# A change to a kernel

A Trainium2 kernel in Tile. Each change is traced through the code before it is run; then its result is given, and at the end why.

## The inputs

From the reference program:

~~~python
kernel_name = 'mk_conv_seq_d1_conv_nchw512_10f044'
def setup_inputs(seed: int = 0):
    np.random.seed(seed)
    _w = jnp.asarray
    def _rec_inputs():
        import jax
        import jax.numpy as jnp
        _gk = jax.random.key(seed)
        x = 7.22e-05 + 1 * jax.random.normal(jax.random.fold_in(_gk, 1), (16, 512, 32, 32), jnp.float32)
        return x
    x = _rec_inputs()
    def _L0_conv_setup():
        import jax, jax.numpy as jnp
        import numpy as np
        NUM_HEADS = 4
        NUM_GROUPS = 8
        EPS = 1e-05
        key = jax.random.key(seed)
        ks = jax.random.split(key, 4)
        b, c, h, w = (16, 512, 32, 32)
        x = jax.random.normal(ks[0], (b, c, h, w), dtype=jnp.float32)
        norm_gamma = jnp.ones((c,), dtype=jnp.float32)
        norm_beta = jnp.zeros((c,), dtype=jnp.float32)
        qkv_w = jax.random.normal(ks[1], (3 * c, c), dtype=jnp.float32) * c ** (-0.5)
        qkv_b = jnp.zeros((3 * c,), dtype=jnp.float32)
        proj_w = jax.random.normal(ks[2], (c, c), dtype=jnp.float32) * c ** (-0.5)
        proj_b = jnp.zeros((c,), dtype=jnp.float32)
        return {'x': x, 'norm_gamma': norm_gamma, 'norm_beta': norm_beta, 'qkv_w': qkv_w, 'qkv_b': qkv_b, 'proj_w': proj_w, 'proj_b': proj_b}
    _L0_conv_all = _L0_conv_setup()
    _L0_conv_in = {k: v for k, v in _L0_conv_all.items() if k in ('norm_gamma', 'norm_beta', 'qkv_w', 'qkv_b', 'proj_w', 'proj_b', )}
    del _L0_conv_all
    return {
        "x": x,
        "L0_conv_norm_gamma": _L0_conv_in["norm_gamma"],
        "L0_conv_norm_beta": _L0_conv_in["norm_beta"],
        "L0_conv_qkv_w": _L0_conv_in["qkv_w"],
        "L0_conv_qkv_b": _L0_conv_in["qkv_b"],
        "L0_conv_proj_w": _L0_conv_in["proj_w"],
        "L0_conv_proj_b": _L0_conv_in["proj_b"],
    }
~~~

## The kernel

This version passes the check below. Parts that the changes do not touch are left out, as marked.

~~~python
import math
from contextlib import ExitStack
import concourse.bass as bass
import concourse.tile as tile
from concourse import mybir
from concourse.bass import ds, ts
from concourse.masks import make_identity
from concourse._compat import with_exitstack
F32 = mybir.dt.float32
I32 = mybir.dt.int32
AF = mybir.ActivationFunctionType
ALU = mybir.AluOpType
AX = mybir.AxisListType
P = 128
HEADS = 4
GROUPS = 8
EPS = 1e-5
BLK = 32
# ... lines 19 to 25 stand in the diff
        nc = self.nc
        st = self.gn.tile([P, self.n // HALF, 6], F32, tag="st", name="st")
        for h in range(self.n // HALF):
            nc.vector.bn_stats(st[:, h, :], x[:, ts(h, HALF)])
        nc.vector.bn_aggr(mv[:, c, :], st.rearrange("p h s -> p (h s)"))
    def group(self, mv):
# ... lines 32 to 38 stand in the diff
        d = gn.tile([P, k], F32, tag="d", name="d")
        nc.vector.tensor_sub(d, mean, mu)
        d2 = gn.tile([P, k], F32, tag="d2", name="d2")
# ... lines 42 to 51 stand in the diff
        nc.vector.tensor_mul(sc, rstd, self.gamma)
        return mu, sc
    def apply(self, xn, x, mu, sc, c, on_scalar):
        nc, beta = self.nc, self.beta[:, c : c + 1]
        nc.vector.tensor_scalar(
            xn, x, mu[:, c : c + 1], sc[:, c : c + 1], ALU.subtract, ALU.mult
        )
        if on_scalar:
            nc.scalar.activation(xn, xn, AF.Identity, bias=beta)
        else:
            nc.vector.tensor_scalar(xn, xn, beta, None, ALU.add)
@with_exitstack
def attention_block(
    ctx: ExitStack,
    tc: tile.TileContext,
    x: bass.AP,
    gamma: bass.AP,
    beta: bass.AP,
    qkv_wT: bass.AP,
    qk_b: bass.AP,
    v_b: bass.AP,
    proj_wT: bass.AP,
    proj_b: bass.AP,
    out: bass.AP,
):
    nc = tc.nc
    B, C, N = x.shape
    NCC = C // P
    NH2 = N // HALF
    NB = N // P
    GC = C // GROUPS
    SCALE = 1.0 / math.sqrt(C // HEADS)
    assert C // HEADS == P and P % GC == 0 and GC % 32 == 0 and NCC == 4 and NH2 == 2
    dims = (B, C, N, NCC, NH2, NB, GC, SCALE)
    const = ctx.enter_context(tc.tile_pool(name="const", bufs=1))
    avg = const.tile([P, P], F32, name="avg")
    neghalf = const.tile([P, NCC], F32, name="neghalf")
    gamma_sb = const.tile([P, NCC], F32, name="gamma_sb")
    beta_sb = const.tile([P, NCC], F32, name="beta_sb")
    qkb_sb = const.tile([P, 2 * NCC], F32, name="qkb_sb")
    vb_sb = const.tile([P, NCC], F32, name="vb_sb")
    projb_sb = const.tile([P, NCC], F32, name="projb_sb")
    flag = const.tile([1, 1], I32, name="flag")
    consts = (avg, neghalf, gamma_sb, beta_sb, qkb_sb, vb_sb, projb_sb)
    sources = (gamma, beta, qkv_wT, qk_b, v_b, proj_wT, proj_b)
    with ExitStack() as fast:
        fast_path(fast, tc, x, sources, out, consts, flag, dims)
    redo = nc.values_load(flag[0:1, 0:1], min_val=0, max_val=1,
                          skip_runtime_bounds_check_because="a comparison's result: 0 or 1")
    with tc.If(redo > 0):
        with ExitStack() as general:
            general_path(general, tc, x, sources, out, consts, dims)
FACTORS = {
# ... lines 105 to 149 stand in the diff
            xs[b, c] = xpool.tile([P, N], F32, tag="x", name=f"x_{b}_{c}")
# ... lines 151 to 195 stand in the diff
            for r in range(2) for h in range(2)
        }
        b["t1"] = b["b12"]
        for n in ("t2", "t3", "t4"):
            b[n] = [
                tpool.tile([P, HALF], F32, tag=f"{prefix}{n}{k}", name=f"{prefix}{n}{k}")
# ... lines 202 to 335 stand in the diff
    def scores(s):
        b, h, j = where(s)
        sc = ps_s.tile([P, N], F32, tag="s", name=f"s_{s}")
        for half in range(NH2):
            nc.tensor.matmul(
                sc[:, ts(half, HALF)], ks[b, h][:, ts(j, P)], qs[b, h][:, ts(half, HALF)],
                start=True, stop=True,
            )
        ps[s] = ppool.tile([P, N], F32, tag="p", name=f"p_{s}")
        nc.scalar.activation(ps[s], sc, AF.Exp, scale=SCALE)
        if j == 1:
            tot[b, h] = lpool.tile([P, N], F32, tag="tot", name=f"tot_{b}_{h}")
            nc.vector.tensor_add(tot[b, h], ps[s - 1], ps[s])
        elif j > 1:
            nc.vector.tensor_add(tot[b, h], tot[b, h], ps[s])
    def denominators(b, h):
        t = tot.pop((b, h))
        tt = lpool.tile([P, N // BLK, BLK], F32, tag="tt", name=f"tt_{b}_{h}")
        nc.vector.transpose(tt.rearrange("p c m -> p (c m)"), t)
        part = lpool.tile([P, N // BLK], F32, tag="part", name=f"part_{b}_{h}")
        nc.vector.tensor_reduce(part, tt, AX.X, ALU.add)
        l = lpool.tile([BLK, 4, BLK], F32, tag="l", name=f"l_{b}_{h}")
        nc.vector.tensor_add(l[:, 0, :], part[ts(0, BLK), :], part[ts(1, BLK), :])
        nc.vector.tensor_add(l[:, 1, :], part[ts(2, BLK), :], part[ts(3, BLK), :])
        nc.vector.tensor_add(l[:, 2, :], l[:, 0, :], l[:, 1, :])
        nc.vector.transpose(l[:, 3, :], l[:, 2, :])
        r = lpool.tile([BLK, BLK], F32, tag="r", bufs=2, name=f"r_{b}_{h}")
        nc.vector.reciprocal(r, l[:, 3, :])
        row = dpool.tile([1, N], F32, tag="row", name=f"row_{b}_{h}")
        nc.sync.dma_start(row.rearrange("o (c i) -> (o c) i", i=BLK), r)
        rinv[b, h] = lpool.tile([P, N], F32, tag="rinv", name=f"rinv_{b}_{h}")
        nc.sync.dma_start(rinv[b, h], row.to_broadcast((P, N)))
        worst = lpool.tile([BLK, BLK], F32, tag="worst", name=f"worst_{b}_{h}")
        i = b * HEADS + h
        nc.vector.scalar_tensor_tensor(
            worst, l[:, 3, :], 1.0, r, ALU.mult, ALU.max, accum_out=spans[:, i : i + 1]
        )
    def weighted_sum(s):
        b, h, j = where(s)
        p = ps.pop(s)
        if j == 0:
            po[b, h] = ps_o.tile([P, N], F32, tag="o", name=f"po_{b}_{h}")
        for half in range(NH2):
            nc.tensor.matmul(
                po[b, h][:, ts(half, HALF)], vs[b, h // 2][:, h % 2, j, :], p[:, ts(half, HALF)],
                start=(j == 0), stop=(j == NB - 1),
# ... lines 382 to 442 stand in the diff
        if s < steps:
            b, h, j = where(s)
            if j == 0:
                plan = plan_head(b, h)
# ... lines 447 to 454 stand in the diff
            weighted_sum(s - 1)
    total = gn.tile([BLK, 1], F32, tag="total", name="total")
    nc.vector.tensor_reduce(total, spans, AX.X, ALU.add)
    most = ps_s.tile([P, N], F32, tag="s", name="most")
    nc.tensor.matmul(most[:1, :1], total, ones, start=True, stop=True)
# ... lines 460 to 469 stand in the diff
    qkv_wT, proj_wT = sources[2], sources[5]
    avg, neghalf, gamma_sb, beta_sb, qkb_sb, vb_sb, projb_sb = consts
    pool = ctx.enter_context(tc.tile_pool(name="g_one", bufs=1))
    work = ctx.enter_context(tc.tile_pool(name="g_two", bufs=2))
    ps_s = ctx.enter_context(tc.tile_pool(name="g_ps_s", bufs=2, space=bass.MemoryType.PSUM))
    ps_t = ctx.enter_context(tc.tile_pool(name="g_ps_t", bufs=2, space=bass.MemoryType.PSUM))
    ps_a = ctx.enter_context(tc.tile_pool(name="g_ps_a", bufs=2, space=bass.MemoryType.PSUM))
    ident = pool.tile([P, P], F32, name="ident")
    make_identity(nc, ident)
    wqkv = [pool.tile([P, 3 * C], F32, name=f"gw_{c}") for c in range(NCC)]
    wproj = [pool.tile([P, C], F32, name=f"gwp_{c}") for c in range(NCC)]
    for c in range(NCC):
        nc.sync.dma_start(wqkv[c], qkv_wT[ts(c, P), :])
        nc.sync.dma_start(wproj[c], proj_wT[ts(c, P), :])
    norm = Norm(nc, work, ps_a, avg, neghalf, gamma_sb, beta_sb, NCC, N)
    def product(lhs, rhs):
        acc = ps_a.tile([P, HALF], F32, tag="acc", name="g_acc")
        for c in range(NCC):
            nc.tensor.matmul(acc, lhs(c), rhs(c), start=(c == 0), stop=(c == NCC - 1))
        return acc
    with tc.For_i(0, B, 1) as b:
        xs = [pool.tile([P, N], F32, name=f"gx_{c}") for c in range(NCC)]
        xn = [pool.tile([P, N], F32, name=f"gxn_{c}") for c in range(NCC)]
        vs = [pool.tile([P, C], F32, name=f"gv_{j}") for j in range(NB)]
        q = [pool.tile([P, N], F32, name=f"gq_{w}") for w in range(2)]
        o = [pool.tile([P, N], F32, name=f"go_{h}") for h in range(HEADS)]
        mv = work.tile([P, NCC, 2], F32, tag="mv", name="g_mv")
        for c in range(NCC):
            nc.sync.dma_start(xs[c], x[ds(b, 1), ts(c, P), :].rearrange("b p n -> (b p) n"))
            norm.chunk(mv, xs[c], c)
        mu, sc = norm.group(mv)
        for c in range(NCC):
            norm.apply(xn[c], xs[c], mu, sc, c, False)
        for j in range(NB):
            acc = product(lambda c: xn[c][:, ts(j, P)], lambda c: wqkv[c][:, 2 * C : 3 * C])
            nc.scalar.copy(vs[j], acc)
        for h in range(HEADS):
            for w in range(2):
                i = w * HEADS + h
                for half in range(NH2):
                    acc = product(
                        lambda c: wqkv[c][:, ts(i, P)], lambda c: xn[c][:, ts(half, HALF)]
                    )
                    nc.scalar.activation(
                        q[w][:, ts(half, HALF)], acc, AF.Identity, bias=qkb_sb[:, i : i + 1]
                    )
            for qb in range(NB):
                s = ps_s.tile([P, N], F32, tag="s", name="g_s")
                for half in range(NH2):
                    nc.tensor.matmul(
                        s[:, ts(half, HALF)], q[0][:, ts(qb, P)], q[1][:, ts(half, HALF)],
                        start=True, stop=True,
                    )
                nmax = work.tile([P, 1], F32, tag="nmax", name="g_nmax")
                nc.vector.tensor_reduce(nmax, s, AX.X, ALU.max, negate=True)
                nc.vector.tensor_scalar_mul(nmax, nmax, SCALE)
                p = work.tile([P, N], F32, tag="p", name="g_p")
                l = work.tile([P, 1], F32, tag="l", name="g_l")
                nc.scalar.activation(p, s, AF.Exp, bias=nmax, scale=SCALE, accum_out=l)
                rinv = work.tile([P, 1], F32, tag="rinv", name="g_rinv")
                nc.vector.reciprocal(rinv, l)
                nc.vector.tensor_scalar_mul(p, p, rinv)
                pT = work.tile([P, NB, P], F32, tag="pT", name="g_pT")
                for g in range(NB // 4):
                    t = ps_t.tile([P, 4, P], F32, tag="t", name="g_t")
                    for i in range(4):
                        nc.tensor.transpose(t[:, i, :], p[:, ts(4 * g + i, P)], ident)
                    nc.vector.tensor_copy(pT[:, 4 * g : 4 * g + 4, :], t)
                acc = ps_a.tile([P, HALF], F32, tag="acc", name="g_po")
                for j in range(NB):
                    nc.tensor.matmul(
                        acc[:, :P], vs[j][:, ts(h, P)], pT[:, j, :],
                        start=(j == 0), stop=(j == NB - 1),
                    )
                nc.scalar.copy(o[h][:, ts(qb, P)], acc[:, :P])
        for i in range(NCC):
            for half in range(NH2):
                acc = product(lambda c: wproj[c][:, ts(i, P)], lambda c: o[c][:, ts(half, HALF)])
                y = work.tile([P, HALF], F32, tag="y", name="g_y")
                nc.vector.scalar_tensor_tensor(
                    y, acc, projb_sb[:, i : i + 1], xs[i][:, ts(half, HALF)], ALU.add, ALU.add
                )
                nc.sync.dma_start(
                    out[ds(b, 1), ts(i, P), ts(half, HALF)].rearrange("b p n -> (b p) n"), y
                )
def kernel(**inputs):
# ... lines 556 to 563 left out
    b, c, h, w = x.shape
    qkv_b = a("L0_conv_qkv_b")
    arrays = {
        "x": np.ascontiguousarray(x.reshape(b, c, h * w)),
        "gamma": columns(a("L0_conv_norm_gamma")),
        "beta": columns(a("L0_conv_norm_beta")),
        "qkv_wT": np.ascontiguousarray(a("L0_conv_qkv_w").T),
        "qk_b": columns(qkv_b[: 2 * c]),
        "v_b": columns(qkv_b[2 * c :]),
        "proj_wT": np.ascontiguousarray(a("L0_conv_proj_w").T),
        "proj_b": columns(a("L0_conv_proj_b")),
    }
    nc = bacc.Bacc("TRN2", target_bir_lowering=False, num_devices=1)
    args = [
        nc.dram_tensor(f"in_{n}", v.shape, mybir.dt.from_np(v.dtype), kind="ExternalInput").ap()
        for n, v in arrays.items()
    ]
    args.append(nc.dram_tensor("out_y", (b, c, h * w), F32, kind="ExternalOutput").ap())
# ... lines 582 to 584 left out
    return r.results[0]["out_y"].reshape(b, c, h, w)
~~~

## The check

Each version is built for the chip and then run in the instruction-level simulator with its race detector on. The run must end, and the outputs must be finite and agree with the reference within bounds. A version can fail by a data race, a semaphore race, a deadlock, NaN or inf, wrong values, a read of memory that it has not written, or a refusal by the build. The simulator fills memory that was never written with NaN and refuses most reads of bytes that still belong to an earlier tile. Tile gives a tile its slot at its first write; tiles of one tag take their slots in the order in which the code first writes them, while other ready work may be reordered; a deadlock over slots is found when the kernel is built.

## Change 1, to the kernel above

~~~diff
--- before.py
+++ after.py
@@ -19,7 +19,8 @@
 HALF = 512
 LIMIT = 1e20
 class Norm:
-    def __init__(self, nc, gn, ps, avg, neghalf, gamma, beta, ncc, n):
+    def __init__(self, nc, gn, ps, avg, neghalf, gamma, beta, ncc, n, tag="acc"):
+        self.tag = tag
         self.nc, self.gn, self.ps, self.avg, self.neghalf = nc, gn, ps, avg, neghalf
         self.gamma, self.beta, self.ncc, self.n = gamma, beta, ncc, n
     def chunk(self, mv, x, c):
@@ -32,7 +33,7 @@
         nc, gn, k = self.nc, self.gn, self.ncc
         mean = gn.tile([P, k], F32, tag="mean", name="mean")
         nc.vector.tensor_copy(mean, mv[:, :, 0])
-        pm = self.ps.tile([P, HALF], F32, tag="acc", name="pm")
+        pm = self.ps.tile([P, HALF], F32, tag=self.tag, name="pm")
         nc.tensor.matmul(pm[:, :k], self.avg, mean, start=True, stop=True)
         mu = gn.tile([P, k], F32, tag="mu", name="mu")
         nc.vector.tensor_copy(mu, pm[:, :k])
@@ -42,10 +43,10 @@
         nc.vector.tensor_mul(d2, d, d)
         v = gn.tile([P, k], F32, tag="vv", name="vv")
         nc.vector.tensor_add(v, d2, mv[:, :, 1])
-        pv = self.ps.tile([P, HALF], F32, tag="acc", name="pv")
+        pv = self.ps.tile([P, HALF], F32, tag=self.tag, name="pv")
         nc.tensor.matmul(pv[:, :k], self.avg, v, start=True, stop=True)
         ve = gn.tile([P, k], F32, tag="ve", name="ve")
-        nc.vector.tensor_scalar_add(ve, pv[:, :k], EPS)
+        self.last = nc.vector.tensor_scalar_add(ve, pv[:, :k], EPS)
         rstd = gn.tile([P, k], F32, tag="rstd", name="rstd")
         nc.gpsimd.tensor_tensor(rstd, ve, self.neghalf, ALU.pow)
         sc = gn.tile([P, k], F32, tag="sc", name="sc")
@@ -105,45 +106,40 @@
     1: ("a11", "b11"), 2: ("a12", "b21"), 3: ("s4", "b22"), 4: ("a22", "t4"),
     5: ("s1", "t1"), 6: ("s2", "t2"), 7: ("s3", "t3"),
 }
+SLOTS = {"a11": 0, "a12": 1, "a21": 2, "s3": 2, "a22": 3, "s1": 4, "s2": 5, "s4": 6}
 KC = 2
-def sums_of_a(eng, a, cols):
-    for k in range(KC):
-        def at(n):
-            return a[n][k][:, cols]
-        eng.tensor_add(at("s1"), at("a21"), at("a22"))
-        eng.tensor_sub(at("s3"), at("a11"), at("a21"))
-        eng.tensor_sub(at("s2"), at("s1"), at("a11"))
-        eng.tensor_sub(at("s4"), at("a12"), at("s2"))
-def sums_of_b(eng, b):
-    for k in range(KC):
-        eng.tensor_sub(b["t3"][k], b["b22"][k], b["b12"][k])
-        eng.tensor_sub(b["t1"][k], b["b12"][k], b["b11"][k])
-        eng.tensor_sub(b["t2"][k], b["b22"][k], b["t1"][k])
-        eng.tensor_sub(b["t4"][k], b["b21"][k], b["t2"][k])
+Q = 256
+OUTER = ((1, 5), (2, 6), (7, 4), (3,))
+ORDER = (1, 2, 6, 5, 7, 4, 3)
 def fast_path(ctx, tc, x, sources, out, consts, flag, dims):
     nc = tc.nc
     B, C, N, NCC, NH2, NB, GC, SCALE = dims
     gamma, beta, qkv_wT, qk_b, v_b, proj_wT, proj_b = sources
     avg, neghalf, gamma_sb, beta_sb, qkb_sb, vb_sb, projb_sb = consts
     HC = C // 2
-    wpool = ctx.enter_context(tc.tile_pool(name="w", bufs=1))
+    PAIRS = HEADS // 2
+    DRAM, PSUM = bass.MemoryType.DRAM, bass.MemoryType.PSUM
+    one = ctx.enter_context(tc.tile_pool(name="one", bufs=1))
+    wpool = ctx.enter_context(tc.tile_pool(name="w", bufs=2))
     xpool = ctx.enter_context(tc.tile_pool(name="x", bufs=NCC))
     tpool = ctx.enter_context(tc.tile_pool(name="t", bufs=1))
-    qkpool = ctx.enter_context(tc.tile_pool(name="qk", bufs=2))
+    rpool = ctx.enter_context(tc.tile_pool(name="r", bufs=1))
+    qkpool = ctx.enter_context(tc.tile_pool(name="qk", bufs=4))
     vpool = ctx.enter_context(tc.tile_pool(name="v", bufs=3))
     opool = ctx.enter_context(tc.tile_pool(name="o", bufs=HEADS + 1))
     ppool = ctx.enter_context(tc.tile_pool(name="p", bufs=3))
     lpool = ctx.enter_context(tc.tile_pool(name="l", bufs=1))
-    upool = ctx.enter_context(tc.tile_pool(name="u", bufs=1))
+    upool = ctx.enter_context(tc.tile_pool(name="u", bufs=2))
     ypool = ctx.enter_context(tc.tile_pool(name="y", bufs=4))
     gn = ctx.enter_context(tc.tile_pool(name="gn", bufs=2))
-    dpool = ctx.enter_context(tc.tile_pool(name="rows", bufs=4, space=bass.MemoryType.DRAM))
-    ps_s = ctx.enter_context(tc.tile_pool(name="ps_s", bufs=2, space=bass.MemoryType.PSUM))
-    ps_o = ctx.enter_context(tc.tile_pool(name="ps_o", bufs=1, space=bass.MemoryType.PSUM))
-    ps_a = ctx.enter_context(tc.tile_pool(name="ps_a", bufs=2, space=bass.MemoryType.PSUM))
-    spans = wpool.tile([BLK, B * HEADS], F32, name="spans")
-    ones = wpool.tile([BLK, 1], F32, name="ones")
-    xs, xb, vs, qs, ks, os_ = {}, {}, {}, {}, {}, {}
+    dpool = ctx.enter_context(tc.tile_pool(name="rows", bufs=4, space=DRAM))
+    kept = ctx.enter_context(tc.tile_pool(name="kept", bufs=1, space=DRAM))
+    ps_s = ctx.enter_context(tc.tile_pool(name="ps_s", bufs=2, space=PSUM))
+    ps_o = ctx.enter_context(tc.tile_pool(name="ps_o", bufs=1, space=PSUM))
+    ps_a = ctx.enter_context(tc.tile_pool(name="ps_a", bufs=1, space=PSUM))
+    spans = one.tile([BLK, B * HEADS], F32, name="spans")
+    ones = one.tile([BLK, 1], F32, name="ones")
+    xs, xb, vs, qs, ks, os_, ob = {}, {}, {}, {}, {}, {}, {}
     mvs, scaled = {}, {}
     def load_x(b):
         for c in range(NCC):
@@ -151,45 +147,38 @@
             eng = (nc.sync, nc.scalar)[c % 2] if b == 0 else nc.sync
             eng.dma_start(xs[b, c], x[b, ts(c, P), :])
     load_x(0)
+    primer = one.tile([BLK, 1], F32, name="primer")
+    nc.vector.memset(ones, 1.0)
+    nc.scalar.activation(primer, ones, AF.Exp)
     nc.vector.memset(avg, 0.0)
     for g in range(P // GC):
         nc.vector.memset(avg[ts(g, GC), ts(g, GC)], 1.0 / GC)
     nc.vector.memset(neghalf, -0.5)
-    nc.vector.memset(ones, 1.0)
-    for t, src in ((gamma_sb, gamma), (beta_sb, beta), (qkb_sb, qk_b)):
+    for t, src in (
+        (gamma_sb, gamma), (beta_sb, beta), (qkb_sb, qk_b), (vb_sb, v_b), (projb_sb, proj_b)
+    ):
         nc.scalar.dma_start(t, src)
-    def w_tiles(name, cols, dma, blocks):
-        w = {}
-        for n in ("a11", "a12", "a21", "a22", "s1", "s2", "s4"):
-            w[n] = [wpool.tile([P, cols], F32, name=f"{name}_{n}_{k}") for k in range(KC)]
-        w["s3"] = w["a21"]
-        for n, src in blocks:
-            for k in range(KC):
-                dma.dma_start(w[n][k], src[ts(k, P), :])
-        return w
-    def blocks_of(first, second):
-        return [
-            ("a11", first[: C // 2, :]), ("a12", first[C // 2 :, :]),
-            ("a21", second[: C // 2, :]), ("a22", second[C // 2 :, :]),
-        ]
-    wqk = w_tiles("wqk", C, nc.sync, blocks_of(qkv_wT[:, 0:C], qkv_wT[:, C : 2 * C]))
-    wv = w_tiles(
-        "wv", HC, nc.scalar,
-        blocks_of(qkv_wT[:, 2 * C : 2 * C + HC], qkv_wT[:, 2 * C + HC : 3 * C]),
-    )
-    nc.scalar.dma_start(vb_sb, v_b)
-    nc.scalar.dma_start(projb_sb, proj_b)
-    wp = w_tiles("wp", HC, nc.scalar, blocks_of(proj_wT[:, 0:HC], proj_wT[:, HC:C]))
-    norm = Norm(nc, gn, ps_a, avg, neghalf, gamma_sb, beta_sb, NCC, N)
+    norm = Norm(nc, gn, ps_a, avg, neghalf, gamma_sb, beta_sb, NCC, N, "y")
     def stats_chunk(b, c):
         if c == 0:
             mvs[b] = gn.tile([P, NCC, 2], F32, tag="mv", name=f"mv_{b}")
         norm.chunk(mvs[b], xs[b, c], c)
     def stats_group(b):
-        scaled[b] = norm.group(mvs.pop(b))
+        mu, sc = norm.group(mvs.pop(b))
+        nmu = None
+        if b > 0:
+            nmu = gn.tile([P, NCC], F32, tag="nmu", name=f"nmu_{b}")
+            nc.vector.tensor_scalar_mul(nmu, mu, -1.0)
+        scaled[b] = mu, sc, nmu
     def normalise(b, c, half=None):
         t = xs[b, c] if half is None else xs[b, c][:, ts(half, HALF)]
-        norm.apply(t, t, *scaled[b], c, True)
+        mu, sc, nmu = scaled[b]
+        if nmu is None:
+            norm.apply(t, t, mu, sc, c, True)
+        else:
+            i = slice(c, c + 1)
+            nc.scalar.activation(t, t, AF.Identity, bias=nmu[:, i])
+            nc.scalar.activation(t, t, AF.Identity, bias=beta_sb[:, i], scale=sc[:, i])
     def halves(tiles, prefix):
         b = {
             f"b{r + 1}{h + 1}": [tiles[2 * r + k][:, ts(h, HALF)] for k in range(KC)]
@@ -202,134 +191,297 @@
                 for k in range(KC)
             ]
         return b
+    def sums_of_b(b, rows=(1, 2), chunks=range(KC)):
+        def sub(o, i, j):
+            for k in chunks:
+                nc.vector.tensor_sub(b[o][k], b[i][k], b[j][k])
+        if 1 in rows:
+            sub("t1", "b12", "b11")
+        if 2 in rows:
+            sub("t2", "b22", "t1")
+            sub("t3", "t2", "b11")
+            sub("t4", "b21", "t2")
     def x_sums(b):
         xb[b] = halves([xs[b, c] for c in range(NCC)], "x")
-        sums_of_b(nc.vector, xb[b])
-    def quad(name, mm, results, shape=None):
-        banks = {}
-        def bank(i):
-            banks[i] = ps_a.tile([P, HALF], F32, tag="acc", name=f"{name}_{i}")
-            return banks[i]
+        sums_of_b(xb[b])
+    def o_blocks(b):
+        ob[b] = halves([os_[b, h] for h in range(HEADS)], "o")
+    def raw_blocks(site):
+        if site == "proj":
+            first, second = proj_wT[:, 0:HC], proj_wT[:, HC:C]
+        else:
+            first = qkv_wT[:, site * Q : (site + 1) * Q]
+            second = qkv_wT[:, C + site * Q : C + (site + 1) * Q]
+        return {
+            "a11": first[: C // 2, :], "a12": first[C // 2 :, :],
+            "a21": second[: C // 2, :], "a22": second[C // 2 :, :],
+        }
+    def load_block(dst, src):
+        to = dst.rearrange("p (r k) d -> p r k d", k=KC)
+        for k in range(KC):
+            nc.sync.dma_start(
+                to[:, :, k, :], src[ts(k, P), :].rearrange("p (r d) -> p r d", d=P)
+            )
+    stage, store = {}, {}
+    for site in (*range(PAIRS), "proj"):
+        for g, group in enumerate(OUTER):
+            store[site, g] = kept.tile(
+                [P, len(group), 7, P], F32, name=f"kept_{site}_{g}"
+            )
+    store["v"] = kept.tile([P, 7, KC, HC], F32, name="kept_v")
+    def stage_blocks(site):
+        raw = raw_blocks(site)
+        st = stage[site] = {}
+        names = ("a11", "a12", "a21", "a22", "s1", "s2")
+        if site == "proj":
+            for n in names[:4]:
+                st[n] = ypool.tile([P, HALF], F32, tag="y", name=f"st_{n}")
+            for i, n in enumerate(names[4:]):
+                st[n] = tpool.tile([P, HALF], F32, tag=f"ot2{i}", name=f"st_{n}")
+        else:
+            for i in range(3):
+                t = opool.tile([P, N], F32, tag="o", name=f"st_{site}_{i}")
+                for h in range(2):
+                    st[names[2 * i + h]] = t[:, ts(h, HALF)]
+        for n in names[:4]:
+            load_block(st[n].rearrange("p (s d) -> p s d", d=P), raw[n])
+    def stage_sums(site):
+        st = stage[site]
+        nc.vector.tensor_add(st["s1"], st["a21"], st["a22"])
+        nc.vector.tensor_sub(st["s2"], st["s1"], st["a11"])
+    def group_weights(site, g, first):
+        group = OUTER[g]
+        w = wpool.tile([P, 2, 7, P], F32, tag="w", name=f"w_{site}_{g}")
+        if not first:
+            nc.sync.dma_start(w[:, : len(group)], store[site, g])
+            return w
+        st, raw = stage[site], raw_blocks(site)
+        for i, p in enumerate(group):
+            n = FACTORS[p][0]
+            flat = w[:, i, 0:4, :].rearrange("p s d -> p (s d)")
+            if n in raw:
+                load_block(w[:, i, 0:4, :], raw[n])
+            elif n == "s1":
+                nc.vector.tensor_add(flat, st["a21"], st["a22"])
+            elif n == "s2":
+                nc.vector.tensor_sub(flat, st["s1"], st["a11"])
+            elif n == "s3":
+                nc.vector.tensor_sub(flat, st["a11"], st["a21"])
+            else:
+                nc.vector.tensor_sub(flat, st["a12"], st["s2"])
+        def at(n):
+            return w[:, : len(group), SLOTS[n], :]
+        nc.vector.tensor_add(at("s1"), at("a21"), at("a22"))
+        nc.vector.tensor_sub(at("s3"), at("a11"), at("a21"))
+        nc.vector.tensor_sub(at("s2"), at("s1"), at("a11"))
+        nc.vector.tensor_sub(at("s4"), at("a12"), at("s2"))
+        nc.sync.dma_start(store[site, g], w[:, : len(group)])
+        return w
+    wv = {}
+    def stage_v():
+        for i, n in enumerate(("a11", "a12", "a21", "a22", "s1", "s2", "s4")):
+            if i < 4:
+                t = ypool.tile([P, HALF], F32, tag="y", name=f"wv_{n}")
+            else:
+                t = tpool.tile([P, HALF], F32, tag=f"ot{2 + i % 2}{i // 6}", name=f"wv_{n}")
+            wv[n] = t.rearrange("p (k m) -> p k m", m=HC)
+        wv["s3"] = wv["a21"]
+        base = 2 * C
+        for n in ("a11", "a12", "a21", "a22"):
+            r, kk = int(n[1]) - 1, int(n[2]) - 1
+            for k in range(KC):
+                nc.sync.dma_start(
+                    wv[n][:, k, :], qkv_wT[ts(KC * kk + k, P), ds(base + r * HC, HC)]
+                )
+    def v_sums():
+        nc.vector.tensor_add(wv["s1"], wv["a21"], wv["a22"])
+        nc.vector.tensor_sub(wv["s2"], wv["s1"], wv["a11"])
+        nc.vector.tensor_sub(wv["s3"], wv["a11"], wv["a21"])
+        nc.vector.tensor_sub(wv["s4"], wv["a12"], wv["s2"])
+        for i, p in enumerate(ORDER):
+            nc.sync.dma_start(store["v"][:, i], wv[FACTORS[p][0]])
+    def strassen(name, mm, out_, spare=False, width=HALF):
+        t = {}
+        def bank(which):
+            if spare:
+                if "both" not in t:
+                    t["both"] = ps_s.tile([P, N], F32, tag="s", name=f"{name}_spare")
+                return t["both"][:, ts("xy".index(which), HALF)]
+            return ps_a.tile([P, HALF], F32, tag=which, name=f"{name}_{which}")
+        def kept_copy(n):
+            t[n] = upool.tile(
+                [P, HALF], F32, tag=n, bufs=1 if n == "u3" else 2, name=f"{name}_{n}"
+            )
+            nc.scalar.copy(t[n][:, :width], t["x"][:, :width])
         def p1():
-            mm(bank(1), 1, True)
-            u["p1"] = upool.tile([P, HALF], F32, tag="p1", name=f"{name}_p1")
-            nc.scalar.copy(u["p1"], banks[1])
+            t["x"] = bank("x")
+            mm(t["x"], 1, True)
+            kept_copy("p1")
+        def p2():
+            t["y"] = bank("y")
+            mm(t["y"], 2, True)
+            out_("c11", t["y"], t["p1"])
         def p6():
-            mm(bank(6), 6, True)
-            u[2] = upool.tile([P, HALF], F32, tag="u2", bufs=2, name=f"{name}_u2")
-            nc.vector.tensor_add(u[2], banks[6], u["p1"])
-        def p2():
-            mm(banks[1], 2, False)
-            results["c11"](banks[1])
+            mm(t["x"], 6, False)
+            kept_copy("u2")
+        def p5():
+            t["y"] = bank("y")
+            mm(t["y"], 5, True)
         def p7():
-            mm(bank(7), 7, True)
-            u[3] = upool.tile([P, HALF], F32, tag="u3", name=f"{name}_u3")
-            nc.vector.tensor_add(u[3], banks[7], u[2])
-        def p5():
-            mm(bank(5), 5, True)
-            results["c22"](banks[5], u[3])
+            mm(t["x"], 7, False)
+            kept_copy("u3")
+            out_("c22", t["y"], t["u3"])
         def p4():
-            mm(banks[7], 4, False)
-            results["c21"](banks[7], u[2])
+            mm(t["x"], 4, False)
+            out_("c21", t["x"])
         def p3():
-            mm(banks[5], 3, False)
-            results["c12"](banks[5], u[2])
-        u = {}
-        return [p1, p6, p2, p7, p5, p4, p3]
-    def qk_units(b, h):
+            mm(t["y"], 3, False)
+            out_("c12", t["y"], t["u2"])
+        units = {1: p1, 2: p2, 3: p3, 4: p4, 5: p5, 6: p6, 7: p7}
+        return [units[i] for i in ORDER]
+    def two_levels(name, site, b, blocks, finish, spare=(), room=None, r3=None):
+        R = {}
+        def part(g, i, row=None):
+            t = R[g][:, i]
+            return t if row is None else t[:, row, :]
+        def group_units(g):
+            group = OUTER[g]
+            n = len(group)
+            have = {}
+            def prepare():
+                have["w"] = group_weights(site, g, b == 0 and site != "proj")
+                if g == 3:
+                    R[g] = r3() if r3 else rpool.tile(
+                        [P, 2, 2, HALF], F32, tag="r0", name=f"{name}_r3"
+                    )
+                else:
+                    R[g] = rpool.tile([P, 2, 2, HALF], F32, tag=f"r{g}", name=f"{name}_r{g}")
+                sums = ("t1", "t2", "t3", "t4")
+                if g in spare:
+                    for m, t in zip(sums, room(f"{name}_{g}")):
+                        have[m] = t.rearrange("p (i q) -> p i q", q=Q)
+                else:
+                    for m in sums:
+                        have[m] = tpool.tile(
+                            [P, 2, Q], F32, tag=f"in_{m}", name=f"{name}_{g}_{m}"
+                        )
+                for i, p in enumerate(group):
+                    def put(o, a, c):
+                        nc.vector.tensor_sub(have[o][:, i, :], inner(i, a), inner(i, c))
+                    put("t1", "b12", "b11")
+                    put("t2", "b22", "t1")
+                    put("t3", "t2", "b11")
+                    put("t4", "b21", "t2")
+            def inner(i, m):
+                if m[0] == "t":
+                    return have[m][:, i, :]
+                outer = blocks()[FACTORS[group[i]][1]]
+                return outer[int(m[1]) - 1][:, ts(int(m[2]) - 1, Q)]
+            def mm(acc, j, first):
+                an, bn = FACTORS[j]
+                for i in range(n):
+                    nc.tensor.matmul(
+                        acc[:, ts(i, Q)], have["w"][:, i, SLOTS[an], :], inner(i, bn),
+                        start=(first and i == 0), stop=True, skip_group_check=True,
+                    )
+            def out_(which, a, c=None):
+                row, half = int(which[1]) - 1, int(which[2]) - 1
+                dst = R[g][:, :n, row, ts(half, Q)]
+                def view(t):
+                    return t[:, : n * Q].rearrange("p (i q) -> p i q", q=Q)
+                if c is None:
+                    nc.scalar.copy(dst, view(a))
+                else:
+                    nc.vector.tensor_add(dst, view(a), view(c))
+            units = strassen(f"{name}_{g}", mm, out_, g in spare, n * Q)
+            first = units[0]
+            units[0] = lambda: (prepare(), first())
+            last = units[-1]
+            units[-1] = lambda: (last(), combine(g))
+            return units
+        def combine(g):
+            if g == 1:
+                finish("c11", part(0, 0), part(1, 0))
+                nc.vector.tensor_add(part(1, 1), part(0, 0), part(1, 1))
+                nc.vector.tensor_add(part(1, 0), part(1, 1), part(0, 1))
+            elif g == 2:
+                nc.vector.tensor_add(part(2, 0), part(1, 1), part(2, 0))
+                finish("c21", part(2, 0), part(2, 1))
+                finish("c22", part(2, 0), part(0, 1))
+            elif g == 3:
+                finish("c12", part(1, 0), part(3, 0))
+        return [group_units(g) for g in range(len(OUTER))]
+    def qk_groups(b, pair, **kw):
+        def finish(which, a, c):
+            of, half = int(which[1]) - 1, int(which[2]) - 1
+            st = (qs, ks)[of]
+            for r in range(2):
+                h = 2 * pair + r
+                if (b, h) not in st:
+                    st[b, h] = qkpool.tile([P, N], F32, tag=f"qk{of}", name=f"qk{of}_{b}_{h}")
+                i = of * HEADS + h
+                nc.vector.scalar_tensor_tensor(
+                    st[b, h][:, ts(half, HALF)], a[:, r, :], qkb_sb[:, i : i + 1], c[:, r, :],
+                    ALU.add, ALU.add,
+                )
+        return two_levels(f"qk_{b}_{pair}", pair, b, lambda: xb[b], finish, **kw)
+    def v_units(b, jj, spare=False):
+        w = {}
+        def weights(i):
+            if b == 0:
+                return wv[FACTORS[i][0]]
+            at = ORDER.index(i)
+            if at % 3 == 0:
+                n = min(3, 7 - at)
+                t = wpool.tile([P, 2 * 7 * P], F32, tag="w", name=f"w_v_{b}_{jj}_{at}")
+                t = t[:, : n * KC * HC].rearrange("p (i k m) -> p i k m", k=KC, m=HC)
+                nc.sync.dma_start(t, store["v"][:, at : at + n])
+                for j in range(n):
+                    w[ORDER[at + j]] = t[:, j]
+            return w[i]
         def mm(acc, i, first):
-            wn, xn = FACTORS[i]
-            for k in range(KC):
-                nc.tensor.matmul(
-                    acc, wqk[wn][k][:, ts(h, P)], xb[b][xn][k],
-                    start=(first and k == 0), stop=(k == KC - 1), skip_group_check=True,
-                )
-        def dst(which, half):
-            store = (qs, ks)[which]
-            if (b, h) not in store:
-                store[b, h] = qkpool.tile(
-                    [P, N], F32, tag=f"qk{which}", name=f"qk{which}_{b}_{h}"
-                )
-            return store[b, h][:, ts(half, HALF)]
-        def bias(which):
-            return qkb_sb[:, which * HEADS + h : which * HEADS + h + 1]
-        def plus(which, half):
-            return lambda acc, u: nc.vector.scalar_tensor_tensor(
-                dst(which, half), acc, bias(which), u, ALU.add, ALU.add
-            )
-        return quad(f"qk_{b}_{h}", mm, {
-            "c11": lambda acc: nc.scalar.activation(dst(0, 0), acc, AF.Identity, bias=bias(0)),
-            "c12": plus(0, 1), "c21": plus(1, 0), "c22": plus(1, 1),
-        })
-    def v_units(b, jj):
-        def mm(acc, i, first):
-            wn, xn = FACTORS[i]
+            wi, bn = weights(i), FACTORS[i][1]
             for g in range(2):
                 for k in range(KC):
                     nc.tensor.matmul(
-                        acc[:, ts(g, HC)], xb[b][xn][k][:, ts(2 * jj + g, P)], wv[wn][k],
+                        acc[:, ts(g, HC)], xb[b][bn][k][:, ts(2 * jj + g, P)], wi[:, k, :],
                         start=(first and g == 0 and k == 0), stop=(k == KC - 1),
                         skip_group_check=True,
                     )
-        def dst(pair, half):
+        def out_(which, a, c=None):
+            pair, half = int(which[1]) - 1, int(which[2]) - 1
             if (b, pair) not in vs:
                 vs[b, pair] = vpool.tile([P, 2, NB, P], F32, tag="v", name=f"v_{b}_{pair}")
             j = half * (NB // 2) + 2 * jj
-            return vs[b, pair][:, :, j : j + 2, :].rearrange("p h j d -> p j h d")
-        def view(t):
-            return t.rearrange("p (j h d) -> p j h d", j=2, h=2)
-        def plus(pair, half):
-            return lambda acc, u: nc.vector.tensor_add(dst(pair, half), view(acc), view(u))
-        return quad(f"v_{b}_{jj}", mm, {
-            "c11": lambda acc: nc.scalar.copy(dst(0, 0), view(acc)),
-            "c12": plus(0, 1), "c21": plus(1, 0), "c22": plus(1, 1),
-        })
-    ob = {}
-    def o_sums(b):
-        ob[b] = halves([os_[b, h] for h in range(HEADS)], "o")
-        sums_of_b(nc.vector, ob[b])
-    def proj_units(b, o):
-        def mm(acc, i, first):
-            wn, on = FACTORS[i]
-            for k in range(KC):
-                nc.tensor.matmul(
-                    acc, wp[wn][k][:, ts(o, P)], ob[b][on][k],
-                    start=(first and k == 0), stop=(k == KC - 1), skip_group_check=True,
+            dst = vs[b, pair][:, :, j : j + 2, :].rearrange("p h j d -> p j h d")
+            def view(t):
+                return t.rearrange("p (j h d) -> p j h d", j=2, h=2)
+            if c is None:
+                nc.scalar.copy(dst, view(a))
+            else:
+                nc.vector.tensor_add(dst, view(a), view(c))
+        return strassen(f"v_{b}_{jj}", mm, out_, spare)
+    def proj_groups(b, eng, **kw):
+        def finish(which, a, c):
+            of, half = int(which[1]) - 1, int(which[2]) - 1
+            for r in range(2):
+                o = 2 * of + r
+                t = ypool.tile([P, HALF], F32, tag="y", name=f"y_{b}_{o}_{half}")
+                dma = nc.sync.dma_start(t, x[b, ts(o, P), ts(half, HALF)])
+                tc.add_manual_dep(
+                    dma.ins, last_eviction[b].ins.name,
+                    mybir.DependencyInfo(
+                        mybir.DependencyClass.Sync, mybir.DependencyReason.DATA
+                    ),
+                    reason="residual",
                 )
-        res = {}
-        def load(which, half):
-            t = ypool.tile([P, HALF], F32, tag="y", name=f"y_{b}_{o}_{which}_{half}")
-            nc.sync.dma_start(t, x[b, ts(o + 2 * which, P), ts(half, HALF)])
-            res[which, half] = t
-        def store(which, half):
-            nc.sync.dma_start(
-                out[b, ts(o + 2 * which, P), ts(half, HALF)], res.pop((which, half))
-            )
-        def bias(which):
-            return projb_sb[:, o + 2 * which : o + 2 * which + 1]
-        def c11(acc):
-            nc.vector.scalar_tensor_tensor(
-                res[0, 0], acc, bias(0), res[0, 0], ALU.add, ALU.add
-            )
-            store(0, 0)
-        def plus(which, half):
-            def f(acc, u):
-                t = upool.tile([P, HALF], F32, tag="yu", bufs=2, name=f"yu_{b}_{o}_{which}_{half}")
-                nc.vector.scalar_tensor_tensor(t, acc, bias(which), u, ALU.add, ALU.add)
-                nc.gpsimd.tensor_add(res[which, half], res[which, half], t)
-                store(which, half)
-            return f
-        units = quad(f"pp_{b}_{o}", mm, {
-            "c11": c11, "c12": plus(0, 1), "c21": plus(1, 0), "c22": plus(1, 1),
-        })
-        first = units[0]
-        def with_loads():
-            for which in range(2):
-                for half in range(NH2):
-                    load(which, half)
-            first()
-        return [with_loads] + units[1:]
-    ps, tot, po, rinv = {}, {}, {}, {}
+                eng.tensor_add(c[:, r, :], c[:, r, :], t)
+                nc.vector.scalar_tensor_tensor(
+                    t, a[:, r, :], projb_sb[:, o : o + 1], c[:, r, :], ALU.add, ALU.add
+                )
+                nc.sync.dma_start(out[b, ts(o, P), ts(half, HALF)], t)
+        return two_levels(f"pp_{b}", "proj", b, lambda: ob[b], finish, **kw)
+    ps, tot, po, rinv, last_eviction = {}, {}, {}, {}, {}
     def where(s):
         bh, j = divmod(s, NB)
         return (*divmod(bh, HEADS), j)
@@ -382,61 +534,95 @@
             )
         if j == NB - 1:
             os_[b, h] = opool.tile([P, N], F32, tag="o", name=f"o_{b}_{h}")
-            nc.scalar.copy(os_[b, h], po.pop((b, h)))
+            last_eviction[b] = nc.scalar.copy(os_[b, h], po.pop((b, h)))
     def divide(b, h):
         nc.vector.tensor_mul(os_[b, h], os_[b, h], rinv.pop((b, h)))
     def spread(plan, units, first, last):
         for i, u in enumerate(units):
             plan[first + i * (last - first) // len(units)].append(u)
-    def plan_head(b, h):
-        plan = [[] for _ in range(NB)]
-        if h == 0:
-            spread(plan, qk_units(b, 1), 0, NB)
-            if b > 0:
-                plan[3].append(lambda: o_sums(b - 1))
-                spread(plan, proj_units(b - 1, 0), 4, NB)
-        elif h == 1:
-            if b > 0:
-                spread(plan, proj_units(b - 1, 1), 0, 4)
-            spread(plan, qk_units(b, 2), 0, NB)
-        elif h == 2:
-            spread(plan, qk_units(b, 3), 0, 4)
-            if b + 1 < B:
-                plan[4].append(lambda: load_x(b + 1))
-                spread(plan, [lambda c=c: stats_chunk(b + 1, c) for c in range(NCC)], 5, 8)
-                plan[7].append(lambda: stats_group(b + 1))
-        elif b + 1 < B:
-            spread(plan, [lambda c=c: normalise(b + 1, c) for c in range(NCC)], 0, 1)
-            plan[0].append(lambda: x_sums(b + 1))
-            spread(
-                plan, qk_units(b + 1, 0) + v_units(b + 1, 0) + v_units(b + 1, 1), 1, NB
-            )
-        return plan
-    for c in range(NCC):
-        stats_chunk(0, c)
-    stats_group(0)
-    for half in range(NH2):
+    def bias_of_v(o):
+        acc = ps_a.tile([P, HALF], F32, tag="y", name=f"pb_{o}")
+        half, r = divmod(o, 2)
         for c in range(NCC):
-            normalise(0, c, half)
-    x_sums(0)
-    sums_of_a(nc.vector, wqk, ts(0, P))
-    sums_of_a(nc.gpsimd, wv, slice(0, HC))
-    sums_of_a(nc.gpsimd, wqk, slice(P, C))
-    for o in range(NCC):
-        acc = ps_a.tile([P, HALF], F32, tag="acc", name=f"pb_{o}")
-        half, oo = divmod(o, 2)
-        for c in range(NCC):
-            block = wp[f"a{half + 1}{c // KC + 1}"][c % KC]
+            block = stage["proj"][f"a{half + 1}{c // KC + 1}"]
             nc.tensor.matmul(
-                acc[:, 0:1], block[:, ts(oo, P)], vb_sb[:, c : c + 1],
+                acc[:, 0:1], block[:, ts(r * KC + c % KC, P)], vb_sb[:, c : c + 1],
                 start=(c == 0), stop=(c == NCC - 1),
             )
         nc.vector.tensor_add(
             projb_sb[:, o : o + 1], projb_sb[:, o : o + 1], acc[:, 0:1]
         )
-    sums_of_a(nc.gpsimd, wp, slice(0, HC))
-    for u in qk_units(0, 0) + v_units(0, 0) + v_units(0, 1):
-        u()
+    def kept_projection():
+        stage_sums("proj")
+        for g in range(len(OUTER)):
+            group_weights("proj", g, True)
+    def plan_head(b, h):
+        plan = [[] for _ in range(NB)]
+        if h == 0:
+            spread(plan, sum(qk_groups(b, 1), []), 0, NB)
+            if b > 0:
+                plan[3].append(lambda: o_blocks(b - 1))
+                plan[3].append(lambda: sums_of_b(ob[b - 1]))
+        elif h == 1:
+            if b == 0:
+                plan[0].append(lambda: stage_blocks("proj"))
+                spread(plan, [lambda o=o: bias_of_v(o) for o in range(NCC)], 2, 6)
+                plan[6].append(kept_projection)
+            else:
+                spread(plan, sum(proj_groups(b - 1, nc.gpsimd), []), 0, NB)
+            if b + 1 < B:
+                plan[1].append(lambda: load_x(b + 1))
+                spread(plan, [lambda c=c: stats_chunk(b + 1, c) for c in range(NCC)], 3, 7)
+                plan[6].append(lambda: stats_group(b + 1))
+                plan[7] += [lambda c=c: normalise(b + 1, c) for c in range(NCC)]
+        elif b + 1 < B:
+            if h == 2:
+                plan[0].append(lambda: x_sums(b + 1))
+                spread(plan, v_units(b + 1, 0) + v_units(b + 1, 1), 1, NB)
+            else:
+                spread(plan, sum(qk_groups(b + 1, 0), []), 0, NB)
+        return plan
+    def warm(n, name):
+        acc = ps_s.tile([P, N], F32, tag="s", name=name)
+        for _ in range(n):
+            ins = nc.tensor.matmul(acc[:, :P], avg, avg, start=True, stop=True)
+            tc.keep_in_program_order(ins)
+    def staggered(lists, lag):
+        at = [(g * lag + i, g, u) for g, us in enumerate(lists) for i, u in enumerate(us)]
+        return [u for _, _, u in sorted(at, key=lambda t: t[:2])]
+    def r3(pool, tag):
+        def f():
+            t = pool.tile([P, N], F32, tag=tag, name=f"r3_{tag}")
+            return t.rearrange("p (i r q) -> p i r q", i=1, r=2)
+        return f
+    def room(pool, tag):
+        def f(name):
+            ts_ = [pool.tile([P, N], F32, tag=tag, name=f"{name}_room_{i}") for i in range(2)]
+            return [t[:, ts(h, HALF)] for t in ts_ for h in range(2)]
+        return f
+    def run(units):
+        for u in units:
+            u()
+    stage_v()
+    stage_blocks(0)
+    for c in range(NCC):
+        stats_chunk(0, c)
+    stats_group(0)
+    before_power = norm.last
+    warm(9, "warm")
+    for half in range(NH2):
+        for c in range(NCC):
+            normalise(0, c, half)
+    with tc.issue_after(before_power.ins):
+        v_sums()
+    x_sums(0)
+    run(staggered([v_units(0, 0), v_units(0, 1, spare=True)], 1))
+    stage_sums(0)
+    run(staggered(
+        qk_groups(0, 0, spare=(1, 3), room=room(opool, "o"), r3=r3(opool, "o")), 4
+    ))
+    stage_blocks(1)
+    stage_sums(1)
     steps = B * HEADS * NB
     plan = []
     for s in range(steps + 1):
@@ -447,8 +633,7 @@
             scores(s)
             if j == 2 and s > NB:
                 divide(*where(s - NB)[:2])
-            for u in plan[j]:
-                u()
+            run(plan[j])
         if s > 0:
             if s % NB == 0:
                 denominators(*where(s - 1)[:2])
@@ -460,10 +645,15 @@
     fine = gn.tile([1, 1], F32, tag="fine", name="fine")
     nc.vector.tensor_scalar(fine, most[:1, :1], LIMIT, None, ALU.is_le)
     nc.vector.tensor_scalar(flag, fine, -1.0, 1.0, ALU.mult, ALU.add)
-    divide(B - 1, HEADS - 1)
-    o_sums(B - 1)
-    for u in proj_units(B - 1, 0) + proj_units(B - 1, 1):
-        u()
+    last = B - 1
+    o_blocks(last)
+    groups = proj_groups(last, nc.vector, spare=(1, 3), room=room(qkpool, "qk1"), r3=r3(qkpool, "qk0"))
+    sums_of_b(ob[last], (1,))
+    run(groups[0])
+    sums_of_b(ob[last], (2,), (0,))
+    divide(last, HEADS - 1)
+    sums_of_b(ob[last], (2,), (1,))
+    run(staggered(groups[1:], 4))
 def general_path(ctx, tc, x, sources, out, consts, dims):
     nc = tc.nc
     B, C, N, NCC, NH2, NB, GC, SCALE = dims
~~~

### Trace

1. Hunks in order.
- `Norm` gains `tag` and `last`.
- The resident weights go. `SLOTS`, `OUTER`, `ORDER` and DRAM tiles `kept_*` come in.
- Pools change: `w` 2 bufs, `r` new, `qk` 4, `u` 2, `ps_a` 1 with tags x and y.
- `b > 0` normalises on ScalarE.
- `strassen`, `two_levels`, `v_units` and `proj_groups` are rewritten, with borrowed tiles from opool and qkpool.
- The residual DMA gets a manual dependency. The plan, prologue and tail are rearranged.

2. PSUM. `ps_s` is 2 x 4 KiB = 4 banks, `ps_o` 2, `ps_a` x and y one each: 8 of 8. The general path still asks for "acc" by default, from its own pool.

3. SBUF, bytes per partition:
- w 14336, x 16384.
- t 12 x 2048 + 4 x 2048 = 32768.
- r 3 x 8192 = 24576, qk 32768, v 24576, o 20480, p 12288.
- l 4096 x 3 + 128 + 512 + 256 + 128 = 13312.
- u 10240, y 8192.
- const 512 + 7 x 32 = 736; one 256 + 64 = 320.
- gn, named tags padded to 32: 448 x 2 = 896.

The sum is 211872 against about 208 KiB (the Trainium skill, SBUF page). It fits with about 1,000 to spare. Tight.

4. Inner algebra. `mm(x,1,True)` gives P1 and `kept_copy("p1")` saves it. y = P2 and c11 = y + p1. `mm(x,6,False)` makes x = P1+P6 = u2. A new y = P5. `mm(x,7,False)` makes x = u3, and c22 = P5 + u3. `mm(x,4,False)` is c21. `mm(y,3,False)` makes P5+P3, plus u2 = c12. These are the Winograd forms for the given factors. t3 is now t2 - b11 = b22 - b12, the old value.

5. Written-bits. `start=(first and i == 0)` clears the bank. i=1 writes columns 256:512 with bits clear, so it overwrites. Later products of the same i add on set bits. In group 3 n=1, and only columns 0:256 are written and read (`width` = 256, `view` cuts at n*Q). In the spare form, x is bank 0 and y bank 1 of one "s" tile, so clearing y leaves x alone. No unwritten column is read.

6. Outer algebra. Group 0 holds P1,P5; group 1 P2,P6; group 2 P7,P4; group 3 P3. combine(1): c11 = P1+P2, then R1[1] = P1+P6, R1[0] = that + P5. combine(2): R2[0] = U3, c21 = U3+P4, c22 = U3+P5. combine(3): R1[0] + P3. The projection's `finish` adds the residual into `c`. Does it spoil a later operand? P2 is overwritten next, P5 was folded into R1[0] already, and P4 and P3 are final. None is reused.

7. Weights. `load_block` puts output block r and contraction block k at slot 2r+k, so a11..a22 = 0..3, as `SLOTS` says. s3 overwrites slot 2 after s1 read a21. The stored shape `[P, len(group), 7, P]` equals the slice `w[:, : len(group)]`. For site "proj" every use loads from DRAM; its writer is `kept_projection` at b=0, h=1, j=6, and its first read is b=1, h=1. `store["v"]` is written in `v_sums` in ORDER and read by `at` 0, 3, 6 with n = 3, 3, 1; 1536 of 1792 elements fit. `bias_of_v` reads slot `r*KC + c%KC`, which matches, and stage blocks are never changed in place.

8. opool "o", 5 slots, prologue. st_0_0, st_0_1, st_0_2, then two room tiles for group 1. Group 3 needs two room tiles and r3. Are three free? `prepare` calls `group_weights` before any write to them, and that is the last reader of a12 and s2; a11 and a21 ended with group 2. So three slots come free with no cycle. st_1_* are first written after that. In steady state ob[b-1] holds four and os_[b,0] takes the fifth; os_[b,1] is first written at h=2, j=0, after the projection units of h=1.

9. Other slots. v: two live plus one; vs[b+1,1] needs vs[b,0], last read by the weighted sum at h=2, j=0, while v units begin at j=1. qk: heads 0 to 3 of one b, four each. x: load_x(b+1) at h=1 follows the last reader of xb[b] at h=0. r0: R[3] comes after combine(2), or is a borrowed tile where staggered. u2, two bufs: with lag 4, group 0's unit 6 sorts before group 1's unit 2. y: four wv tiles, then four projection stage tiles.

10. PSUM tag y. In h=1 with b ≥ 1, j=6 holds units 21..24, that is group 3's p1, p2, p6, p5, and then `stats_group`, whose `pm` also wants y. The p5 tile stays live until p3, unit 27 at j=7. Can this deadlock? p7, p4 and p3 read nothing from `pm`, and need no new y tile. `pm` is the next y first-write, so tag order holds. Other ready work may be reordered, so p3 and its eviction go ahead and free the slot. `normalise(b+1)` waits, and only x_sums(b+1) at h=2 follows from it. Delay, not a cycle.

11. Tail. `run(groups[0])` precedes `divide(last, 3)`. Group 0 uses b11 and t1, heads 0 and 1 only. Row 2, chunk 0 is head 2; chunk 1 is head 3, after the divide. Groups 1 to 3 follow both. The borrowed qk tiles are free once scores end.

12. Operands. Each `tensor_add` in `out_` has one PSUM input. GpSimd adds c and t, both SBUF. ScalarE computes scale*in+bias, so x - mu, then sc*(.)+beta, is right. `nmu` is made whenever b > 0. The manual dependency names an eviction already traced (head 3 of b), so it points backwards. `issue_after(before_power.ins)` ties v_sums behind an earlier VectorE instruction, also backwards. `warm` reads avg, set by memset, and its tile has no reader. The Trainium skill does not say how `keep_in_program_order` behaves; nothing printed makes it close a cycle.

13. Weighing. No wrong index, missing writer or slot cycle was found. The riskiest access is `pm` on tag y amid an open product; it is closed by `mm(t["y"], 3, False)`, which depends on nothing from `pm`. What remains is the space margin of about 1,000 bytes and slot scheduling. The forecast is a pass.

Verdict before the run: it passes the check (chance of passing: 81 in 100).

### Result

The version passed the check. It also gave the right result on a Trainium2 chip.

## Why change 1 passed

A near version deadlocked:

~~~text
DeadlockException: Deadlock detected!
Tile ot21_1623 (needed by I-1631, InstTensorTensor from kernel.py::197) is waiting for a slot of tag 'ot21' (without tag= or offset=, a tile's tag is its name) of pool 't' (bufs=1); all of that tag's slots are held by st_s2_825.
Tile x_3_0_2916 (needed by I-2917, InstDMACopy from kernel.py::148) is waiting for a slot of tag 'x' of pool 'x' (bufs=4); all of that tag's slots are held by x_2_0_1834, x_2_1_1836, x_2_2_1838, x_2_3_1840.
Tile pp_0_1_y_1887 (needed by I-1888, InstMatmult from kernel.py::383) is waiting for a slot of tag 'y' of pool 'ps_a' (bufs=1); all of that tag's slots are held by pp_0_1_y_1879.
[cut]
~~~

From that version to this one:

~~~diff
--- before.py
+++ after.py
@@ -301,5 +301,5 @@
         for i, p in enumerate(ORDER):
             nc.sync.dma_start(store["v"][:, i], wv[FACTORS[p][0]])
-    def strassen(name, mm, out_, spare=False):
+    def strassen(name, mm, out_, spare=False, width=HALF):
         t = {}
         def bank(which):
@@ -313,5 +313,5 @@
                 [P, HALF], F32, tag=n, bufs=1 if n == "u3" else 2, name=f"{name}_{n}"
             )
-            nc.scalar.copy(t[n], t["x"])
+            nc.scalar.copy(t[n][:, :width], t["x"][:, :width])
         def p1():
             t["x"] = bank("x")
@@ -350,5 +350,5 @@
             have = {}
             def prepare():
-                have["w"] = group_weights(site, g, b == 0)
+                have["w"] = group_weights(site, g, b == 0 and site != "proj")
                 if g == 3:
                     R[g] = r3() if r3 else rpool.tile(
@@ -394,5 +394,5 @@
                 else:
                     nc.vector.tensor_add(dst, view(a), view(c))
-            units = strassen(f"{name}_{g}", mm, out_, g in spare)
+            units = strassen(f"{name}_{g}", mm, out_, g in spare, n * Q)
             first = units[0]
             units[0] = lambda: (prepare(), first())
~~~

The easiest place to break is the slot of `st_s2`. `stage_blocks("proj")` puts s1 and s2 in tags `ot20` and `ot21` of a pool with `bufs=1`, which `halves(..., "o")` uses again for t2 in `sums_of_b(ob[b - 1])`. The tile is safe only if its last reader need not wait for that write.

In this version the last reader is `kept_projection` at b=0, h=1, j=6. Later projections load from DRAM, because `prepare` passes `b == 0 and site != "proj"`.

The near version passed `b == 0`. `proj_groups(b - 1, ...)` run in image 1 has b=0 inside, so it took `first=True` and computed weights from `stage["proj"]` again at h=1. The write of t2 stands earlier, at h=0, j=3. It waited for `st_s2_825`, whose remaining reader was in the projection's group 3, where s4 is computed as a12 - s2. That group's weight tile takes tag `w` of a pool with `bufs=2`, so it needs a slot that group 1 or group 2 holds; group 1 (P6) needs that t2 for its inner sums, and group 2 (P7, P4) needs t3 and t4, which are computed from it. The message names it: `ot21_1623` waits, the slot is held by `st_s2_825`. The x and `pp_0_1_y` waits are likely consequences.

Rule, from the message: a first write waits until the slot's holder is released. The circular order comes from the code. The width hunks, which keep group 3 from copying columns 256 to 511 that its product never wrote, play no part in this message.

The trace in hindsight. Step 7 decided it: "every use loads from DRAM", with `kept_projection` before the first read. It is true but was used for data only; no step checked who releases `ot20` and `ot21` before t2 of the o blocks, and step 9 skipped pool `t`. Step 5 closed the other changed lines, the width.

Step 10 is false in "only x_sums(b+1) at h=2 follows from it": `v_units` and `qk_groups` also read the normalised x tiles directly through `xb`, for example b11. The conclusion of no cycle stands.

Step 3 recounts to 211872 bytes, about 1,000 under the limit; the pass settles that margin, and the `pm` wait in step 10. Step 12's `keep_in_program_order` was a guess about unseen behaviour.

To carry over. When staged weights borrow single-buffer tags, list every call that can still read the staged tiles, with the argument values it really receives (here b - 1), and check that the last one precedes the next first write of each tag.
